# A change to a kernel

A Trainium2 kernel in raw Bass. Each change is traced through the code before it is run; then its result is given, and at the end why.

## The inputs

The reference program's inputs, by name, type and shape:

~~~text
x: float32 [1250, 512]
src: int32 [41250]
dst: int32 [41250]
node_vec1: float32 [1250, 1]
L0_gnn_f_w1: float32 [64, 16]
L0_gnn_f_b1: float32 [16]
L0_gnn_f_w2: float32 [16, 16]
L0_gnn_f_b2: float32 [16]
L0_gnn_s1_w: float32 [4, 16, 512]
L0_gnn_s1_b: float32 [4, 512]
L0_gnn_b1_w: float32 [4, 16, 512]
L0_gnn_b1_b: float32 [4, 512]
L0_gnn_wq: float32 [4, 512, 512]
L0_gnn_bq: float32 [4, 512]
L0_gnn_wk: float32 [4, 512, 512]
L0_gnn_bk: float32 [4, 512]
L0_gnn_wv: float32 [4, 512, 512]
L0_gnn_bv: float32 [4, 512]
L0_gnn_wo: float32 [4, 512, 512]
L0_gnn_bo: float32 [4, 512]
L0_gnn_s2_w: float32 [4, 16, 512]
L0_gnn_s2_b: float32 [4, 512]
L0_gnn_b2_w: float32 [4, 16, 512]
L0_gnn_b2_b: float32 [4, 512]
L0_gnn_m_w1: float32 [4, 512, 512]
L0_gnn_m_b1: float32 [4, 512]
L0_gnn_m_w2: float32 [4, 512, 512]
L0_gnn_m_b2: float32 [4, 512]
L0_mix_Wqkv: float32 [512, 1536]
L0_mix_bqkv: float32 [1536]
L0_mix_Pmat: float32 [64, 256]
L0_mix_Wproj: float32 [512, 512]
L0_mix_bproj: float32 [512]
L0_mix_W1: float32 [512, 1024]
L0_mix_b1: float32 [1024]
L0_mix_W2: float32 [1024, 512]
L0_mix_b2: float32 [512]
L0_mix_g1: float32 [512]
L0_mix_be1: float32 [512]
L0_mix_g2: float32 [512]
L0_mix_be2: float32 [512]
L0_ffn_gate_w: float32 [512, 16]
L0_ffn_gate_b: float32 [16]
L0_ffn_shared_w1: float32 [512, 768]
L0_ffn_shared_b1: float32 [768]
L0_ffn_shared_w2: float32 [384, 512]
L0_ffn_shared_b2: float32 [512]
L0_ffn_shared_act: float32 [5]
L0_ffn_expert_w1: float32 [16, 512, 768]
L0_ffn_expert_b1: float32 [16, 768]
L0_ffn_expert_w2: float32 [16, 384, 512]
L0_ffn_expert_b2: float32 [16, 512]
L0_ffn_expert_act: float32 [16, 5]
~~~

## The kernel

This version passes the check below. Parts that the changes do not touch are left out, as marked.

~~~python
from contextlib import ExitStack
import concourse.bass as bass
from concourse import mybir
F32 = mybir.dt.float32
F16 = mybir.dt.float16
BF16 = mybir.dt.bfloat16
I32 = mybir.dt.int32
U32 = mybir.dt.uint32
ALU = mybir.AluOpType
ACT = mybir.ActivationFunctionType
AX = mybir.AxisListType
ENG = mybir.EngineType
ds = bass.ds
N = 1250
D = 512
P = 125
NT = N // P
KC = D // 128
EPS = 1e-5
NOT_AN_EDGE = -1e30
BANK = 512
SPANS = [(0, 500), (500, 500), (1000, 250)]
GNN_LAYERS = 4
GNN_HEADS = 4
COND = 16
COND_ROWS = COND + 2
PART_PAIRS = [(0, 0), (0, 1), (1, 0), (0, 2), (1, 1), (2, 0)]
FREQ = 32
E_EDGES = 41250
EDGE_TILES = 4
HOT_RING = 8
HOT_DST = 8
EDGE_GROUPS = -(-E_EDGES // (128 * EDGE_TILES))
WINDOW = E_EDGES * P * 11 // (N * 10 * 128 * EDGE_TILES) + 2
MIX_HEADS = 8
MIX_DH = 64
MIX_F = 256
MIX_H = 1024
EXPERTS = 16
FFN_I = 384
IC = FFN_I // 128
SLOT_TILES = (2 * N + EXPERTS * 127) // 128
SLOT_UNROLL = 3
SLOT_ROUNDS = -(-SLOT_TILES // SLOT_UNROLL)
SLOT_COLS_TILES = SLOT_UNROLL * SLOT_ROUNDS
SLOT_TILES_PADDED = SLOT_COLS_TILES + 1
HW_DMAS, SW_DMAS = 24, 8
ROUND = 1.5 * 2.0 ** 23
class Queue:
    def __init__(self, eng, sem, loop):
        self.eng, self.sem, self.loop = eng, sem, loop
        self.count, self.seen = 0, {}
    def did(self, ins):
        ins.then_inc(self.sem, 1)
        self.count += 1
        return (self.sem, self.count)
    def need(self, *done):
        for d in done:
            if d is None:
                continue
            sem, value = d
            if self.seen.get(sem.name, -(1 << 30)) < value:
                self.loop.wait(self.eng, sem, value)
                self.seen[sem.name] = value
class Loop:
    def __init__(self):
        self.before, self.each, self.iteration = {}, {}, 0
    def wait(self, eng, sem, value):
        value = value + self.before.get(sem.name, 0)
        each = self.each.get(sem.name, 0)
        if each:
            eng.wait_ge(sem, self.iteration * each + value)
        elif value > 0:
            eng.wait_ge(sem, value)
class Core:
    def __init__(self, nc, ctx):
        self.nc = nc
        self.loop = Loop()
        mk = lambda name: ctx.enter_context(nc.semaphore(name))
        self.pe = Queue(nc.tensor, mk("pe_done"), self.loop)
# ... lines 81 to 86 left out
        sems = [q.sem for q in self.queues] + self.dma_sems
        self.first = min(s.num for s in sems)
        self.last = max(s.num for s in sems)
        assert self.last - self.first == len(sems) - 1
        self.dma_count = [0] * len(self.dma_sems)
        self.next_dma = 0
# ... lines 93 to 97 left out
    def load(self, out, in_, *after, by=None):
        q = by or self.sp
        q.need(*after)
        n = self.next_dma
        self.next_dma = (n + 1) % HW_DMAS
        q.need((self.dma_sems[n], 16 * self.dma_count[n]))
        q.eng.dma_start(out, in_, allow_slow_non_contiguous=True).then_inc(self.dma_sems[n], 16)
        self.dma_count[n] += 1
        return (self.dma_sems[n], 16 * self.dma_count[n])
# ... lines 107 to 119 left out
    def restart(self):
# ... lines 121 to 123 left out
        for n, c in enumerate(self.sw_count):
            if c:
                self.sp.need((self.sw_sems[n], 16 * c))
        self.nc.all_engine_barrier(sems_to_clear=range(self.first, self.last + 1))
        for q in self.queues:
            q.count, q.seen = 0, {}
# ... lines 130 to 133 left out
    def counted(self):
        n = {q.sem.name: q.count for q in self.queues}
        n.update({sem.name: 16 * c for sem, c in zip(self.dma_sems, self.dma_count)})
        return n
    def count_anew(self):
        for q in self.queues:
            q.count, q.seen = 0, {}
        self.dma_count = [0] * len(self.dma_sems)
        self.next_dma = 0
    def enter_loop(self):
        self.loop.before = self.counted()
        self.count_anew()
        return self.loop.before
    def next_iterations(self, iteration):
        self.loop.each, self.loop.iteration = self.counted(), iteration
        self.count_anew()
        return self.loop.each
    def leave_loop(self, iterations):
        assert self.counted() == self.loop.each
        total = {k: v + iterations * self.loop.each[k] for k, v in self.loop.before.items()}
        since = {k: self.loop.each[k] - v for k, v in total.items()}
        self.loop.before, self.loop.each, self.loop.iteration = {}, {}, 0
        for q in self.queues:
            q.count, q.seen = total[q.sem.name], {}
        self.dma_count = [total[sem.name] // 16 for sem in self.dma_sems]
        return since
    def bank(self):
        b = self.next_bank
        self.next_bank = (b + 1) % self.ring
        self.pe.need(self.bank_free[b])
        return b
def earlier(tokens, counted):
    return {key: [(sem, value - counted.get(sem.name, 0)) for sem, value in group] for key, group in tokens.items()}
def build(nc, a, out):
    with ExitStack() as ctx:
        core = Core(nc, ctx)
        psum = ctx.enter_context(nc.psum_tensor("psum", [128, 8 * BANK], F32))
        ident = ctx.enter_context(nc.sbuf_tensor("ident", [128, 128], F32))
        xn_dram = nc.dram_tensor("xn_scratch", [N, D], F32)
        flag_dram = nc.dram_tensor("flag_scratch", [NT, EDGE_GROUPS], I32)
        window_dram = nc.dram_tensor("window_scratch", [NT, 2], I32)
        core.psum, core.ident = psum, ident
        m = core.pool.did(nc.gpsimd.memset(ident[:], 0.0))
        core.pool.need(m)
        core.pool.did(nc.gpsimd.affine_select(out=ident[:], in_=ident[:], compare_op=ALU.not_equal, fill=1.0,
                                              base=0, pattern=[[-1, 128]], channel_multiplier=1))
        core.restart()
        x = ctx.enter_context(nc.sbuf_tensor("x", [P, NT, D], F32))
        with nc.sbuf_tensor("ln_count", [P, NT, N], F32) as ln_count:
            with nc.sbuf_tensor("cond", [COND_ROWS, N], F32) as cond:
# ... lines 184 to 188 left out
def rows_view(dram):
    return dram[:, :].rearrange("(t p) d -> p t d", p=P)
def layer_norm_rows(nc, core, x, out, stat, mv, rstd, after=(), out_free=()):
# ... lines 192 to 207 left out
class TileNorm:
    def __init__(self, nc, core, x, out, stat, mv, rstd, turn):
        self.nc, self.core, self.x, self.out = nc, core, x, out
        self.stat, self.mv, self.rstd, self.turn = stat, mv, rstd, turn
        self.ready, self.normed = {}, {}
    def tile(self, t, x_done):
        if t < NT:
            self.start(t, x_done)
        if 1 <= t <= NT:
            self.normalise(t - 1)
        if t >= 2:
            self.turn(t - 2, self.normed[t - 2])
    def finish(self):
        self.tile(NT, None)
        self.tile(NT + 1, None)
    def start(self, t, x_done):
        nc, dve, act = self.nc, self.core.dve, self.core.act
        stat, mv, rstd = self.stat, self.mv, self.rstd
        dve.need(x_done)
        s = dve.did(nc.vector.bn_stats(stat[:, t, :], self.x[:, t, :]))
        dve.need(s)
        s = dve.did(nc.vector.bn_aggr(mv[:, t, :], stat[:, t, :]))
        dve.need(s)
        s = dve.did(nc.vector.tensor_scalar(rstd[:, t:t + 1], mv[:, t, 1:2], EPS, None, ALU.add))
        act.need(s)
        self.ready[t] = act.did(nc.scalar.activation(rstd[:, NT + t:NT + t + 1], rstd[:, t:t + 1], ACT.Sqrt))
    def normalise(self, t):
        nc, dve, mv, rstd = self.nc, self.core.dve, self.mv, self.rstd
        dve.need(self.ready[t])
        s = dve.did(nc.vector.reciprocal(rstd[:, t:t + 1], rstd[:, NT + t:NT + t + 1]))
        dve.need(s)
        self.normed[t] = dve.did(nc.vector.tensor_scalar(self.out[:, t, :], self.x[:, t, :], mv[:, t, 0:1],
                                                         rstd[:, t:t + 1], ALU.subtract, ALU.mult))
def turn_tile(nc, core, src, n_chunks, done, width=128):
    pe = core.pe
    pe.need(done)
    b = core.bank()
    for c in range(n_chunks):
        ins = nc.tensor.transpose(core.psum[0:width, b * BANK + c * P:b * BANK + (c + 1) * P],
                                  src[:, c * width:(c + 1) * width], core.ident[0:P, 0:P])
    return b, pe.did(ins)
def turned(core, b, rows=128, n=KC):
    return core.psum[0:rows, b * BANK:b * BANK + n * P].rearrange("p (c n) -> p c n", n=P)
def cols_product(nc, core, w, x, n_out, k_chunks, ready, evacuate):
    pe = core.pe
    for start, width in SPANS:
        pe.need(*ready)
        for o in range(n_out):
            b = core.bank()
            for k in range(k_chunks):
                ins = nc.tensor.matmul(core.psum[0:128, b * BANK:b * BANK + width], w(k, o), x(k, start, width),
                                       start=(k == 0), stop=(k == k_chunks - 1))
            s = pe.did(ins)
            core.bank_free[b] = evacuate(o, start, width, core.psum[0:128, b * BANK:b * BANK + width], s)
def rows_product(nc, core, x, w, k_chunks, ready, evacuate, tile_ready=None):
    pe = core.pe
    for t in range(NT):
        pe.need(*ready)
        if tile_ready:
            pe.need(tile_ready[t])
        b = core.bank()
        acc = core.psum[0:P, b * BANK:b * BANK + D]
        for k in range(k_chunks):
            ins = nc.tensor.matmul(acc, x(k, t * P, P), w(k), start=(k == 0), stop=(k == k_chunks - 1))
        core.bank_free[b] = evacuate(t, acc, pe.did(ins))
def condition(nc, core, a, sb, x, xn_dram, cond):
    pe, dve, act, pool = core.pe, core.dve, core.act, core.pool
    psum = core.psum
# ... lines 276 to 321 left out
        core.bank_free[b] = act.did(nc.scalar.activation(gate[:, start:start + width],
                                                         psum[0:COND, b * BANK:b * BANK + width], ACT.Sigmoid,
                                                         bias=f_b[:, 0:1]))
# ... lines 325 to 337 left out
        core.bank_free[b] = dve.did(nc.vector.tensor_scalar(cond[0:COND, start:start + width],
                                        psum[0:COND, b * BANK:b * BANK + width],
                                        f_b[:, 1:2], None, ALU.add))
# ... lines 341 to 343 left out
def edge_counts(nc, core, a, flag_dram, window_dram, ln_count, x, xn_dram, cond):
    pe, dve, act, pool = core.pe, core.dve, core.act, core.pool
    T, G, W = EDGE_TILES, EDGE_GROUPS, WINDOW
# ... lines 347 to 349 left out
    psum = core.psum
    with ExitStack() as ctx:
        sb = lambda name, shape, dt=F32: ctx.enter_context(nc.sbuf_tensor(name, shape, dt))
# ... lines 353 to 368 left out
        outside_i = sb("outside_i", [NT, G], I32)
        first = sb("first", [NT, 4])
        window_i = sb("window_i", [NT, 2], I32)
        flags = sb("flags", [1, NT * G], I32)
# ... lines 373 to 423 left out
        dve.need(s)
        s = dve.did(nc.vector.tensor_reduce(first[:, 0:1], outside[:], AX.X, ALU.min))
        dve.need(s)
        s = dve.did(nc.vector.tensor_scalar(first[:, 0:1], first[:, 0:1], float(G - W), None, ALU.min))
        dve.need(s)
        s = dve.did(nc.vector.tensor_scalar(first[:, 2:3], first[:, 0:1], float(W), None, ALU.add))
        dve.need(s)
        s = dve.did(nc.vector.tensor_scalar(outside[:], iota_f[:], first[:, 2:3], None, ALU.is_ge))
        dve.need(s)
        s = dve.did(nc.vector.tensor_tensor(outside[:], outside[:], meets_b[:], ALU.mult))
        dve.need(s)
        s = dve.did(nc.vector.tensor_reduce(first[:, 1:2], outside[:], AX.X, ALU.max))
        dve.did(nc.vector.tensor_copy(outside_i[:], outside[:]))
        dve.need(s)
        s = dve.did(nc.vector.tensor_copy(window_i[:], first[:, 0:2]))
        s1 = core.load(flag_dram[:, :], outside_i[:], s)
        s2 = core.load(window_dram[:, :], window_i[:], s)
# ... lines 441 to 446 left out
        def sum_tile(lhs, rhs, bank, first_tile, last_tile):
            for start in range(0, N, BANK):
                width = min(BANK, N - start)
                ins = nc.tensor.matmul(psum[0:P, bank * BANK + start:bank * BANK + start + width], lhs,
                                       rhs[:, start:start + width], start=first_tile, stop=last_tile)
            return ins
        last = {}
        LOTS = W * T // HOT_DST
# ... lines 455 to 531 left out
        for j in range(NT):
            next(conditioning, None)
            dve.need(none_free[j % 2])
            dve.did(nc.vector.tensor_scalar(none[:, j % 2, :], counts[:, j, :], 0.0, NOT_AN_EDGE, ALU.is_equal,
# ... lines 536 to 547 left out
def gnn(nc, core, a, x, cond, ln_count):
    pe, dve, act, pool = core.pe, core.dve, core.act, core.pool
    psum = core.psum
    H = GNN_HEADS
    Q_SCALE = float(128) ** -0.5
    with ExitStack() as ctx:
        sb = lambda name, shape, dt=F32: ctx.enter_context(nc.sbuf_tensor(name, shape, dt))
# ... lines 555 to 575 left out
        def split(src, rest, parts, stacked, which, *after):
            dve.need(*after)
            for n in range(3):
                s = dve.did(nc.vector.tensor_copy(parts[n], src if n == 0 else rest))
                for row, pair in enumerate(PART_PAIRS):
                    if pair[which] == n:
                        copied.append(core.load(stacked[row * COND_ROWS:(row + 1) * COND_ROWS], parts[n], s))
                dve.need(s)
                if n < 2:
                    s = dve.did(nc.vector.tensor_tensor(rest, src if n == 0 else rest, parts[n], ALU.subtract))
                    dve.need(s)
        def weight_rows(name, layer):
            return a[name][ds(layer, 1), :, :].rearrange("l (c p) o -> p (l c) o", p=128)
        def bias_row(name, layer, n=P):
            return a[name][ds(layer, 1), :].rearrange("l o -> (l o)").partition_broadcast(n)
        def load_cond_w(layer, *after):
            got = []
            for n, (wn, bn) in enumerate((("s1_w", "s1_b"), ("b1_w", "b1_b"), ("s2_w", "s2_b"), ("b2_w", "b2_b"))):
                got.append(core.load(cond_w[0:COND, n, :], a["L0_gnn_" + wn][ds(layer, 1), :, :].rearrange(
                    "l c d -> (l c) d"), *after))
                got.append(core.load(cond_w[COND:COND + 1, n, :], a["L0_gnn_" + bn][ds(layer, 1), :]))
            return got
        def split_cond_w(*after):
            flat = v_rows[0:COND_ROWS, :, :].rearrange("p t d -> p (t d)")
            rest = flat[:, 0:4 * D]
            parts = flat[:, 4 * D:10 * D].bitcast(BF16)
            split(cond_w[:].rearrange("p n d -> p (n d)"), rest, [parts[:, n * 4 * D:(n + 1) * 4 * D] for n in range(3)],
                  cond_w_parts[:].rearrange("p n d -> p (n d)"), 1, *after)
        def load_bias_cols(layer, *after):
            return [core.load(bias_cols[:, n, :], a["L0_gnn_" + name][ds(layer, 1), :].rearrange(
                "l (c p) -> p (l c)", p=128), *after) for n, name in enumerate(("bq", "bk", "m_b1"))]
        class Norm:
            def __init__(self, which, got):
                self.which, self.got = which, got
                self.pair, self.ready, self.normed = {}, {}, {}
            def tile(self, t, x_done):
                if t < NT:
                    self.start(t, x_done)
                if 1 <= t <= NT:
                    self.scale(t - 1)
                if t >= 2:
                    self.turn(t - 2)
# ... lines 618 to 633 left out
            def scale(self, t):
                (b0, s0), (b1, s1) = self.pair[t]
                dve.need(self.ready[t], s0)
                r = dve.did(nc.vector.reciprocal(rstd[:, t:t + 1], rstd[:, NT + t:NT + t + 1]))
                core.bank_free[b0] = s = dve.did(nc.vector.scalar_tensor_tensor(
                    v_rows[:, t, :], x[:, t, :], mv[:, t, 0:1], psum[0:P, b0 * BANK:b0 * BANK + D],
                    ALU.subtract, ALU.mult))
                dve.need(r, s, s1)
                core.bank_free[b1] = self.normed[t] = dve.did(nc.vector.scalar_tensor_tensor(
                    v_rows[:, t, :], v_rows[:, t, :], rstd[:, t:t + 1], psum[0:P, b1 * BANK:b1 * BANK + D],
                    ALU.mult, ALU.add))
            def turn(self, t):
                b, s = turn_tile(nc, core, v_rows[:, t, :], KC, self.normed[t])
                act.need(s)
                core.bank_free[b] = act.did(nc.scalar.copy(y_cols[:, :, t * P:(t + 1) * P], turned(core, b)))
            def finish(self):
                self.tile(NT, None)
                self.tile(NT + 1, None)
                return (act.sem, act.count)
# ... lines 653 to 661 left out
        for t in range(NT):
            dve.need(*copied)
            norm.tile(t, None)
        norm.finish()
        core.restart()
        def one_layer(layer, last):
# ... lines 668 to 672 left out
            def to_q(o, start, width, acc, s):
                act.need(s)
                return act.did(nc.scalar.activation(q_cols[:, o, start:start + width], acc, ACT.Identity,
                                                    bias=bias_cols[:, 0, o:o + 1], scale=Q_SCALE))
            def to_k(o, start, width, acc, s):
                dve.need(s)
                return dve.did(nc.vector.tensor_scalar(k_cols[:, o, start:start + width], acc,
                                                       bias_cols[:, 1, o:o + 1], None, ALU.add))
            def to_v(t, acc, s):
                dve.need(s)
                return dve.did(nc.vector.tensor_tensor(v_rows[:, t, :], acc, bias_rows[:, :], ALU.add))
# ... lines 684 to 700 left out
            got_b2 = core.load(bias_rows[:, :], bias_row("L0_gnn_m_b2", layer), x_bo)
            steps = [(h, t) for h in range(H) for t in range(NT)]
            soft = {}
            turn_free = [core.bank_free[3:6]]
# ... lines 705 to 709 left out
            def scores(n):
                nonlocal s_free
                h, t = steps[n]
                u = n % 2
                pe.need(q_done, k_done, s_free)
# ... lines 715 to 729 left out
            def normalise(n, s):
                u = n % 2
                dve.need(s)
                s = dve.did(nc.vector.tensor_scalar(row_max[:, u, 2:3], row_max[:, u, 2:3], 1e-30, None, ALU.max))
                dve.need(s)
                s = dve.did(nc.vector.reciprocal(row_max[:, u, 3:4], row_max[:, u, 2:3]))
                dve.need(s)
                return dve.did(nc.vector.tensor_scalar(prob[:, u, :], prob[:, u, :], row_max[:, u, 3:4], None,
                                                       ALU.mult))
# ... lines 739 to 758 left out
            def weigh(g, part):
                h, t = steps[2 * g]
                b = 6 + g % 2
                pe.need(v_done, *pair_done[g])
# ... lines 763 to 776 left out
            pending = {}
            n_steps = len(steps)
            for n in range(n_steps + 1):
                ready = normalise(n - 1, pending[n - 1]) if n >= 1 else None
# ... lines 781 to 798 left out
            def add_to_x(t, acc, s):
                dve.need(s, x_bo)
                s = dve.did(nc.vector.tensor_tensor(x[:, t, :], x[:, t, :], acc, ALU.add))
                norm.tile(t, s)
                return s
# ... lines 804 to 816 left out
            def to_hidden(o, start, width, acc, s):
                act.need(s)
                return act.did(nc.scalar.activation(k_cols[:, o, start:start + width], acc, ACT.Relu,
                                                    bias=bias_cols[:, 2, o:o + 1]))
# ... lines 821 to 828 left out
            def add_mlp(t, acc, s):
                dve.need(s, x_b2)
                s = dve.did(nc.vector.tensor_tensor(x[:, t, :], x[:, t, :], acc, ALU.add))
                if not last:
                    norm.tile(t, s)
                return s
# ... lines 835 to 842 left out
def performer(nc, core, a, gnn_x, xn_dram):
    pe, dve, act, pool = core.pe, core.dve, core.act, core.pool
    psum = core.psum
    H, DH, F = MIX_HEADS, MIX_DH, MIX_F
    K_SUM_SMALL = 1e-6 * 16.0
    with ExitStack() as ctx:
        sb = lambda name, shape, dt=F32: ctx.enter_context(nc.sbuf_tensor(name, shape, dt))
# ... lines 850 to 882 left out
        def norm_to_cols(which):
            cols_ready = {}
            def turn(t, ready):
                b, s = turn_tile(nc, core, h_rows[:, t, :], KC, ready)
                act.need(s)
                for c in range(KC):
                    ins = nc.scalar.activation(cols[:, c, t * P:(t + 1) * P],
                                               psum[0:128, b * BANK + c * P:b * BANK + (c + 1) * P], ACT.Identity,
                                               bias=gb[:, 2 * which + 1, c:c + 1], scale=gb[:, 2 * which, c:c + 1])
                    core.bank_free[b] = cols_ready[t] = act.did(ins)
            return TileNorm(nc, core, x, h_rows, stat, mv, rstd, turn), cols_ready
        norm, cols_ready = norm_to_cols(0)
        for t in range(NT):
            norm.tile(t, got_x[t])
        norm.finish()
        cs = lambda k, start, width: cols[:, k, start:start + width]
        def to_q(o, start, width, acc, s):
            act.need(s)
            return act.did(nc.scalar.activation(q_cols[:, o, start:start + width], acc, ACT.Identity,
                                                bias=bqk[:, 0, o:o + 1]))
        def to_k(o, start, width, acc, s):
            dve.need(s)
            return dve.did(nc.vector.tensor_scalar(k_cols[:, o, start:start + width], acc, bqk[:, 1, o:o + 1],
                                                   None, ALU.add))
        def to_v(t, acc, s):
            dve.need(s)
            return dve.did(nc.vector.tensor_tensor(v_rows[:, t, :, 0:DH], acc.rearrange("p (h d) -> p h d", d=DH),
                                                   bias_rows[:, 0, :].rearrange("p (h d) -> p h d", d=DH), ALU.add))
# ... lines 911 to 938 left out
        LAG = 2
# ... lines 940 to 942 left out
        core.next_bank = 0
# ... lines 944 to 970 left out
        core.bank_free[6], core.bank_free[7] = free_acc[6], free_acc[7]
# ... lines 972 to 976 left out
        def turn_output(t):
            b, s = turn_tile(nc, core, h_rows[:, t, :], KC, tile_done[t])
            act.need(s)
            core.bank_free[b] = cols_ready[t] = act.did(nc.scalar.copy(cols[:, :, t * P:(t + 1) * P],
                                                                       turned(core, b)))
# ... lines 982 to 1017 left out
        def add_to_x(t, acc, s):
            dve.need(s, x_b)
            return dve.did(nc.vector.tensor_tensor(x[:, t, :], x[:, t, :], acc, ALU.add))
        norm, cols_ready2 = norm_to_cols(1)
        heads_turned = (pe.sem, pe.count)
        def project(t, acc, s):
            dve.need(heads_turned)
            s = add_to_x(t, acc, s)
            norm.tile(t, s)
            return s
# ... lines 1028 to 1036 left out
        def to_hidden(o, start, width, acc, s):
            act.need(s)
            dst = q_cols if o < KC else k_cols
            return act.did(nc.scalar.activation(dst[:, o % KC, start:start + width], acc, ACT.Gelu,
                                                bias=b1[:, o:o + 1]))
# ... lines 1042 to 1053 left out
        def add_all(t, acc, s):
            dve.need(s, x_b)
            return dve.did(nc.vector.tensor_tensor(gnn_x[:, t, :], x[:, t, :], acc, ALU.add))
# ... lines 1057 to 1059 left out
def moe(nc, core, a, x, out):
    pe, dve, act, pool = core.pe, core.dve, core.act, core.pool
    psum = core.psum
    S = SLOT_TILES_PADDED
    xf_dram = nc.dram_tensor("normed_rows", [N, D], F32)
    slot_dram = nc.dram_tensor("slot_nodes", [S * 128, 1], I32)
    expert_dram = nc.dram_tensor("slot_experts", [S, 1], I32)
    param_dram = nc.dram_tensor("swiglu_params", [EXPERTS + 1, 8], F32)
    y_dram = nc.dram_tensor("slot_outputs", [SLOT_UNROLL * SLOT_ROUNDS * 128, D], F32)
    with ExitStack() as ctx:
        sb = lambda name, shape, dt=F32: ctx.enter_context(nc.sbuf_tensor(name, shape, dt))
        weight = sb("m_weight", [P, NT, 2])
        pos = sb("m_pos", [P, 2 * NT], U32)
        slot_node = sb("m_slot_node", [128, S], U32)
        slot_cols = sb("m_slot_cols", [128, KC, SLOT_COLS_TILES * 128])
        slot_expert = sb("m_slot_expert", [1, S], I32)
        with ExitStack() as first:
            sb1 = lambda name, shape, dt=F32: first.enter_context(nc.sbuf_tensor(name, shape, dt))
# ... lines 1078 to 1153 left out
            s = core.load(param_dram[:, :], prm[:], s)
            got_prm = core.load(shared_prm[:], param_dram[EXPERTS, :].partition_broadcast(128), s)
            cols_ready = {}
            def turn(t, ready):
                b, s = turn_tile(nc, core, n_rows[:, t, :], KC, ready)
                act.need(s)
                core.bank_free[b] = cols_ready[t] = act.did(nc.scalar.copy(cols[:, :, t * P:(t + 1) * P],
                                                                           turned(core, b)))
            norm = TileNorm(nc, core, x, n_rows, stat, mv, rstd, turn)
            for t in range(NT):
                norm.tile(t, None)
            norm.finish()
            normed = norm.normed[NT - 1]
            xf_stored = core.load(rows_view(xf_dram), n_rows[:], normed)
            pe.need(*got)
            dve.need(*got, consts)
            for t in range(NT):
                pe.need(cols_ready[t])
                b = core.bank()
                for k in range(KC):
                    ins = nc.tensor.matmul(psum[0:P, b * BANK:b * BANK + EXPERTS], cols[:, k, t * P:(t + 1) * P],
                                           gate_w[:, k, :], start=(k == 0), stop=(k == KC - 1))
                s = pe.did(ins)
                dve.need(s)
                core.bank_free[b] = s = dve.did(nc.vector.tensor_tensor(
                    logit[:, t, :], psum[0:P, b * BANK:b * BANK + EXPERTS], gate_b[:, :], ALU.add))
            logits = s
            gathered = []
            def gather(i, ready):
                pool.need(ready)
                gathered.append(core.indirect(xf_dram[:, :], rows_ring[:, i % NT, :], slot_node[:, i:i + 1],
                                              scatter=False))
            def assign():
                dve.need(logits)
                s = dve.did(nc.vector.tensor_reduce(small[:, :, 0], logit[:], AX.X, ALU.max))
                dve.need(s)
                s = dve.did(nc.vector.tensor_scalar(small[:, :, 0], small[:, :, 0], -1.0, None, ALU.mult))
                act.need(s)
                for t in range(NT):
                    s = act.did(nc.scalar.activation(logit[:, t, :], logit[:, t, :], ACT.Exp, bias=small[:, t, 0:1],
                                                     accum_out=small[:, t, 1:2]))
                dve.need(s)
                s = dve.did(nc.vector.reciprocal(small[:, :, 2], small[:, :, 1]))
                dve.need(s)
                for t in range(NT):
                    s = dve.did(nc.vector.tensor_scalar(logit[:, t, :], logit[:, t, :], small[:, t, 2:3], None, ALU.mult))
                dve.need(s)
                for t in range(NT):
                    s = dve.did(nc.vector.max(top[:, t, :], logit[:, t, :]))
                dve.need(s)
                for t in range(NT):
                    s = dve.did(nc.vector.max_index(top_i[:, t, :], top[:, t, :], logit[:, t, :]))
                dve.need(s)
                s = dve.did(nc.vector.tensor_copy(top_f[:], top_i[:, :, 0:2]))
                s = dve.did(nc.vector.tensor_tensor(small[:, :, 0], top[:, :, 0], top[:, :, 1], ALU.add))
                dve.need(s)
                s = dve.did(nc.vector.reciprocal(small[:, :, 1], small[:, :, 0]))
                dve.need(s)
                for n in range(2):
                    s = dve.did(nc.vector.tensor_tensor(weight[:, :, n], top[:, :, n], small[:, :, 1], ALU.mult))
                dve.need(s)
                for t in range(NT):
                    for n in range(2):
                        s = dve.did(nc.vector.tensor_scalar(pick[:, n, t, :], lane[:, :], top_f[:, t, n:n + 1], None,
                                                            ALU.is_equal))
                dve.need(s)
                s = dve.did(nc.vector.tensor_tensor(member[:], pick[:, 0], pick[:, 1], ALU.add))
                flat = lambda v: v.rearrange("p t e -> p (t e)")
                yield
                pe.need(s, consts)
                b_rank, b_tot = 6, 7
                bank = lambda b, n=NT * EXPERTS, p=P: psum[0:p, b * BANK:b * BANK + n]
                nc.tensor.matmul(bank(b_rank), before[:, :], flat(member[:]), start=True, stop=True)
                s = pe.did(nc.tensor.matmul(bank(b_tot), ones[:, :], flat(member[:]), start=True, stop=True))
                dve.need(s)
                s = dve.did(nc.vector.tensor_reduce(total[:], bank(b_tot).rearrange("p (t e) -> p e t", e=EXPERTS), AX.X,
                                                    ALU.add))
                dve.need(s)
                s = dve.did(nc.vector.tensor_scalar(tiles_of[:, 0, :], total[:], 1.0 / 128, 127.0 / 256, ALU.mult, ALU.add))
                dve.need(s)
                s = dve.did(nc.vector.tensor_scalar(tiles_of[:, 0, :], tiles_of[:, 0, :], ROUND, None, ALU.add))
                dve.need(s)
                s = dve.did(nc.vector.tensor_scalar(tiles_of[:, 0, :], tiles_of[:, 0, :], -ROUND, None, ALU.add))
                dve.need(s)
                s = dve.did(nc.vector.tensor_copy(tiles_of[:, 1, :], tiles_of[:, 0, :]))
                dve.need(s)
                cur, step = 1, 1
                while step < EXPERTS:
                    other = 3 - cur
                    dve.did(nc.vector.tensor_copy(tiles_of[:, other, 0:step], tiles_of[:, cur, 0:step]))
                    s = dve.did(nc.vector.tensor_tensor(tiles_of[:, other, step:], tiles_of[:, cur, step:],
                                                        tiles_of[:, cur, 0:EXPERTS - step], ALU.add))
                    dve.need(s)
                    cur, step = other, 2 * step
                ends = tiles_of[:, cur, :]
                s = dve.did(nc.vector.tensor_tensor(start_of[:, 0, :], ends, tiles_of[:, 0, :], ALU.subtract))
                s2 = dve.did(nc.vector.tensor_scalar(passed[:], tiles_of[0:S, cur, :], slot_id[:, 0:1], None, ALU.is_le))
                dve.need(s, s2)
                s = dve.did(nc.vector.tensor_scalar(start_of[:, 0, :], start_of[:, 0, :], 128.0, None, ALU.mult))
                s2 = dve.did(nc.vector.tensor_reduce(expert_f[:], passed[:], AX.X, ALU.add))
                dve.need(s, s2)
                s2 = dve.did(nc.vector.tensor_scalar(expert_i[:], expert_f[:], float(EXPERTS - 1), None, ALU.min))
                s2 = core.load(expert_dram[:, :], expert_i[:], s2)
                got_e = core.load(slot_expert[:], expert_dram[:, :].rearrange("s a -> (s a)").rearrange(
                    "(a s) -> a s", a=1), s2)
                for t in range(NT):
                    s = dve.did(nc.vector.tensor_tensor(start_of[:, t + 1, :], start_of[:, t, :],
                                                        psum[0:P, b_tot * BANK + t * EXPERTS:b_tot * BANK + (t + 1) * EXPERTS],
                                                        ALU.add))
                    dve.need(s)
                s = dve.did(nc.vector.tensor_tensor(flat(place[:]), bank(b_rank), flat(start_of[:, 0:NT, :]), ALU.add))
                core.bank_free[b_rank] = core.bank_free[b_tot] = s
                dve.need(s)
                for n in range(2):
                    s = dve.did(nc.vector.tensor_tensor(member[:], place[:], pick[:, n], ALU.mult))
                    dve.need(s)
                    s = dve.did(nc.vector.tensor_reduce(pos_f[:, n, :], member[:], AX.X, ALU.add))
                    dve.need(s)
                s = dve.did(nc.vector.tensor_copy(pos[:, :], pos_f[:].rearrange("p n t -> p (n t)")))
                pool.need(s, zeroed)
                scattered = []
                for n in range(2):
                    for t in range(NT):
                        i = n * NT + t
                        scattered.append(core.indirect(slot_dram[:, :], node_id[:, t:t + 1], pos[:, i:i + 1], scatter=True))
                got_s = core.load(slot_rows_i[:], slot_dram[:, :].rearrange("(s p) a -> s (p a)", p=128), *scattered)
                for t in range(NT):
                    for n in range(2):
                        s = dve.did(nc.vector.tensor_scalar(pick[:, n, t, :], pick[:, n, t, :], weight[:, t, n:n + 1],
                                                            None, ALU.mult))
                dve.need(s)
                s = dve.did(nc.vector.tensor_tensor(cw[:], pick[:, 0], pick[:, 1], ALU.add))
                yield
                for t in range(NT):
                    b, s2 = turn_tile(nc, core, cw[:, t, :], 1, s, width=EXPERTS)
                    dve.need(s2)
                    core.bank_free[b] = last = dve.did(nc.vector.tensor_copy(cw_cols[:, t * P:(t + 1) * P],
                                                                             psum[0:EXPERTS, b * BANK:b * BANK + P]))
                pool.need(*got, normed)
                for t in range(NT):
                    x_b = pool.did(nc.gpsimd.tensor_tensor(x[:, t, :], x[:, t, :], shared_b2[:, :], ALU.add))
                pe.need(last)
                for t in range(NT):
                    b = core.bank()
                    s = pe.did(nc.tensor.matmul(psum[0:P, b * BANK:b * BANK + D], cw_cols[:, t * P:(t + 1) * P],
                                                b2[:, :], start=True, stop=True))
                    dve.need(s, x_b)
                    core.bank_free[b] = dve.did(nc.vector.tensor_tensor(x[:, t, :], x[:, t, :],
                                                                        psum[0:P, b * BANK:b * BANK + D], ALU.add))
                yield
                dve.need(got_s)
                s = dve.did(nc.vector.tensor_copy(slot_rows[:], slot_rows_i[:]))
                pe.need(s)
                b = core.bank()
                s = pe.did(nc.tensor.transpose(psum[0:128, b * BANK:b * BANK + S], slot_rows[:, :], core.ident[0:S, 0:S]))
                dve.need(s)
                core.bank_free[b] = dve.did(nc.vector.tensor_copy(slot_node[:], psum[0:128, b * BANK:b * BANK + S]))
                pool.need(core.bank_free[b], xf_stored)
                for i in range(NT):
                    gather(i, None)
                yield
            core.ring = 6
            assignment = assign()
            next(assignment)
            act.need(got_prm, *got_b1)
            dve.need(got_prm)
            q = shared_prm
            free = [None, None]
            n = 0
            for start, width in SPANS:
                for c in range(IC):
                    g_, u_, sg = (scratch[n % 2][:, i, 0:width] for i in range(3))
                    banks = []
                    for half in range(2):
                        b = core.bank()
                        pe.need(got_w1)
                        for k in range(KC):
                            col = c * 256 + half
                            ins = nc.tensor.matmul(psum[0:128, b * BANK:b * BANK + width],
                                                   w1[:, k, col:col + 255:2], cols[:, k, start:start + width],
                                                   start=(k == 0), stop=(k == KC - 1))
                        banks.append((b, pe.did(ins)))
                    act.need(free[n % 2])
                    for half, dst in enumerate((g_, u_)):
                        b, s = banks[half]
                        act.need(s)
                        core.bank_free[b] = act.did(nc.scalar.activation(
                            dst, psum[0:128, b * BANK:b * BANK + width], ACT.Identity, bias=b1[:, half, c:c + 1]))
                        dve.need(core.bank_free[b])
                        s = dve.did(nc.vector.tensor_scalar(dst, dst, q[:, 3 + half:4 + half],
                                                            q[:, 5 + half:6 + half], ALU.min, ALU.max))
                        if half == 0:
                            act.need(s)
                            sig = act.did(nc.scalar.activation(sg, g_, ACT.Sigmoid, scale=q[:, 0:1]))
                    dve.need(sig)
                    s = dve.did(nc.vector.scalar_tensor_tensor(sg, g_, q[:, 1:2], sg, ALU.mult, ALU.mult))
                    dve.need(s)
                    free[n % 2] = dve.did(nc.vector.scalar_tensor_tensor(
                        hidden[:, c, start:start + width], u_, q[:, 2:3], sg, ALU.add, ALU.mult))
                    n += 1
                    if n in (2, 4, 9):
                        next(assignment)
            h_done = (dve.sem, dve.count)
            def add_shared(t, acc, s):
                dve.need(s)
                s = dve.did(nc.vector.tensor_tensor(x[:, t, :], x[:, t, :], acc, ALU.add))
                for i in range(t * SLOT_COLS_TILES // NT, (t + 1) * SLOT_COLS_TILES // NT):
                    turn_slots(i)
                return s
            def turn_slots(i):
                pe.need(gathered[i])
                b = core.bank()
                for c in range(KC):
                    ins = nc.tensor.transpose(psum[0:128, b * BANK + c * 128:b * BANK + (c + 1) * 128],
                                              rows_ring[:, i % NT, c * 128:(c + 1) * 128], core.ident[:, :])
                s = pe.did(ins)
                q = act if i % 2 else dve
                q.need(s, h_done)
                dst = slot_cols[:, :, i * 128:(i + 1) * 128]
                src = psum[0:128, b * BANK:(b + 1) * BANK].rearrange("p (c n) -> p c n", n=128)
                core.bank_free[b] = q.did(nc.scalar.copy(dst, src) if i % 2 else nc.vector.tensor_copy(dst, src))
                if i + NT < SLOT_COLS_TILES:
                    gather(i + NT, s)
            rows_product(nc, core, lambda k, s0, m: hidden[:, k, s0:s0 + m], lambda k: w2[:, k, :], IC,
                         (h_done, got_w2), add_shared)
            core.ring = 8
            core.restart()
        U = SLOT_UNROLL
        loop = ctx.enter_context(ExitStack())
        ring = lambda name, shape: [loop.enter_context(nc.sbuf_tensor(f"{name}{i}", shape, F32)) for i in range(U)]
        ew1 = ring("m_ew1_", [128, KC, 2 * FFN_I])
        ew2 = ring("m_ew2_", [128, IC, D])
        eb1 = ring("m_eb1_", [128, 2 * FFN_I])
        eprm = ring("m_eprm", [128, 8])
        x_cols = ring("m_x_cols", [128, KC, 128])
        h = ring("m_h", [128, 2 * FFN_I])
        gate = ring("m_gate", [128, FFN_I])
        t_cols = ring("m_t_cols", [128, IC, 128])
        TURN_BANK, OUT_BANK = 6, 7
        def expert_of(tile):
            return nc.scalar.value_load(slot_expert[0:1, ds(tile, 1)], min_val=0, max_val=EXPERTS - 1)
        def load_up(e, u, done):
            last["w1", u] = [
                core.load(ew1[u][:], a["L0_ffn_expert_w1"][ds(e, 1), :, :].rearrange("l (c p) o -> p (l c) o", p=128),
                          *done, by=core.act),
                core.load(eb1[u][:], a["L0_ffn_expert_b1"][ds(e, 1), :].rearrange("l o -> (l o)")
                          .partition_broadcast(128), by=core.act),
                core.load(eprm[u][:], param_dram[ds(e, 1), :].rearrange("l o -> (l o)").partition_broadcast(128),
                          by=core.act)]
        def load_down(e, u, done):
            last["w2", u] = [core.load(ew2[u][:], a["L0_ffn_expert_w2"][ds(e, 1), :, :].rearrange(
                "l (c p) o -> p (l c) o", p=128), *done, by=core.act)]
        last = {}
        def done(*key):
            return last.get(key, [])
        def take_x(tile, u):
            act.need(*done("up", u))
            last["x", u] = [act.did(nc.scalar.copy(x_cols[u][:], slot_cols[:, :, ds(tile * 128, 128)]))]
        def up(u, c0, cn):
            base = 2 * u * BANK + c0
            pe.need(*done("x", u), *done("w1", u), *done("bias", u))
            for k in range(KC):
                ins = nc.tensor.matmul(psum[0:128, base:base + cn], x_cols[u][:, k, :], ew1[u][:, k, c0:c0 + cn],
                                       start=(k == 0), stop=(k == KC - 1))
            if c0 + cn == 2 * FFN_I:
                last["up", u] = [pe.did(ins)]
        def swiglu(u):
            q = eprm[u]
            dve.need(*done("up", u), *done("w1", u), *done("stored", u))
            act.need(*done("w1", u), *done("turn", u))
            s = dve.did(nc.vector.tensor_tensor(h[u][:], psum[0:128, 2 * u * BANK:2 * u * BANK + 2 * FFN_I],
                                                eb1[u][:], ALU.add))
            last["bias", u] = [s]
            dve.need(s)
            g_, u_ = h[u][:, 0:2 * FFN_I:2], h[u][:, 1:2 * FFN_I:2]
            s = dve.did(nc.vector.tensor_scalar(g_, g_, q[:, 3:4], q[:, 5:6], ALU.min, ALU.max))
            dve.did(nc.vector.tensor_scalar(u_, u_, q[:, 4:5], q[:, 6:7], ALU.min, ALU.max))
            act.need(s)
            s = act.did(nc.scalar.activation(gate[u][:], g_, ACT.Sigmoid, scale=q[:, 0:1]))
            dve.need(s)
            s = dve.did(nc.vector.scalar_tensor_tensor(gate[u][:], g_, q[:, 1:2], gate[u][:], ALU.mult, ALU.mult))
            dve.need(s)
            last["swiglu", u] = [dve.did(nc.vector.scalar_tensor_tensor(gate[u][:], u_, q[:, 2:3], gate[u][:],
                                                                        ALU.add, ALU.mult))]
        def turn_gate(u):
            pe.need(*done("swiglu", u), *done("turn bank"))
            for c in range(IC):
                ins = nc.tensor.transpose(psum[0:128, TURN_BANK * BANK + c * 128:TURN_BANK * BANK + (c + 1) * 128],
                                          gate[u][:, c * 128:(c + 1) * 128], core.ident[:, :])
            s = pe.did(ins)
            last["turn", u] = [s]
            act.need(s, *done("down", u))
            last["turn bank",] = [act.did(nc.scalar.copy(
                t_cols[u][:], psum[0:128, TURN_BANK * BANK:TURN_BANK * BANK + FFN_I].rearrange("p (c n) -> p c n",
                                                                                             n=128)))]
        def down(u):
            pe.need(*done("turn bank"), *done("out bank"), *done("w2", u))
            for k in range(IC):
                ins = nc.tensor.matmul(psum[0:128, OUT_BANK * BANK:(OUT_BANK + 1) * BANK], t_cols[u][:, k, :],
                                       ew2[u][:, k, :], start=(k == 0), stop=(k == IC - 1))
            last["down", u] = [pe.did(ins)]
        def store(tile, u):
            act.need(*done("down", u), *done("swiglu", u))
            s = act.did(nc.scalar.copy(h[u][:, 0:D], psum[0:128, OUT_BANK * BANK:(OUT_BANK + 1) * BANK]))
            last["out bank",] = [s]
            last["stored", u] = [core.load(y_dram[ds(tile * 128, 128), :], h[u][:, 0:D], s, by=core.act)]
        def experts(it, ends=False):
            for u in range(U):
                v = (u + 1) % U
                more = not ends or u < U - 1
                if not ends:
                    e_down, e_up = expert_of(U * it + u + U), expert_of(U * it + u + 1 + U)
                if more:
                    up(v, 0, BANK)
                turn_gate(u)
                if more:
                    up(v, BANK, 2 * FFN_I - BANK)
                if not ends or u < U - 2:
                    take_x(U * it + u + 2, (u + 2) % U)
                if more:
                    swiglu(v)
                down(u)
                store(U * it + u, u)
                if not ends:
                    load_down(e_down, u, done("down", u))
                    load_up(e_up, v, done("up", v) + done("swiglu", v))
        for u in range(U):
            e = expert_of(u)
            load_up(e, u, ())
            load_down(e, u, ())
        take_x(0, 0)
        take_x(1, 1)
        up(0, 0, BANK)
        up(0, BANK, 2 * FFN_I - BANK)
        swiglu(0)
        load_up(expert_of(U), 0, done("up", 0) + done("swiglu", 0))
        last = earlier(last, core.enter_loop())
        experts(0)
        last = earlier(last, core.next_iterations(None))
        with nc.Fori(1, SLOT_ROUNDS - 1) as it:
            core.loop.iteration = it
            experts(it)
        last = earlier(last, core.leave_loop(SLOT_ROUNDS - 1))
        stored = [s for u in range(U) for s in done("stored", u)]
        experts(SLOT_ROUNDS - 1, ends=True)
        stored += [s for u in range(U) for s in done("stored", u)]
        pool.need(*stored)
        sb = lambda name, shape, dt=F32: loop.enter_context(nc.sbuf_tensor(name, shape, dt))
        back = [sb(f"m_back{i}", [P, D]) for i in range(4)]
        free = [None] * 4
        for i in range(2 * NT):
            n, t = i % 2, i // 2
            j = n * NT + t
            pool.need(free[i % 4])
            s = core.indirect(y_dram[:, :], back[i % 4][:], pos[:, j:j + 1], scatter=False)
            dve.need(s)
            free[i % 4] = s = dve.did(nc.vector.scalar_tensor_tensor(x[:, t, :], back[i % 4][:], weight[:, t, n:n + 1],
                                                                     x[:, t, :], ALU.mult, ALU.add))
            dve.need(s)
            if n == 1:
                core.load(out[t * P:(t + 1) * P, :], x[:, t, :], s)
        core.restart()
_INS = ['x', 'src', 'dst', 'node_vec1', 'L0_gnn_f_w1', 'L0_gnn_f_b1', 'L0_gnn_f_w2', 'L0_gnn_f_b2', 'L0_gnn_s1_w',
        'L0_gnn_s1_b', 'L0_gnn_b1_w', 'L0_gnn_b1_b', 'L0_gnn_wq', 'L0_gnn_bq', 'L0_gnn_wk', 'L0_gnn_bk',
        'L0_gnn_wv', 'L0_gnn_bv', 'L0_gnn_wo', 'L0_gnn_bo', 'L0_gnn_s2_w', 'L0_gnn_s2_b', 'L0_gnn_b2_w',
        'L0_gnn_b2_b', 'L0_gnn_m_w1', 'L0_gnn_m_b1', 'L0_gnn_m_w2', 'L0_gnn_m_b2', 'L0_mix_Wqkv', 'L0_mix_bqkv',
        'L0_mix_Pmat', 'L0_mix_Wproj', 'L0_mix_bproj', 'L0_mix_W1', 'L0_mix_b1', 'L0_mix_W2', 'L0_mix_b2',
        'L0_mix_g1', 'L0_mix_be1', 'L0_mix_g2', 'L0_mix_be2', 'L0_ffn_gate_w', 'L0_ffn_gate_b',
        'L0_ffn_shared_w1', 'L0_ffn_shared_b1', 'L0_ffn_shared_w2', 'L0_ffn_shared_b2', 'L0_ffn_shared_act',
        'L0_ffn_expert_w1', 'L0_ffn_expert_b1', 'L0_ffn_expert_w2', 'L0_ffn_expert_b2', 'L0_ffn_expert_act']
def kernel(**inputs):
    import numpy as _np
    import concourse.bacc as _bacc
    from concourse import mybir as _mybir
    from concourse.bass_utils import run_bass_kernel_spmd as _run
    nc = _bacc.Bacc("TRN2", target_bir_lowering=False, num_devices=1)
    arrays, aps = {}, {}
    for name in _INS:
        v = _np.ascontiguousarray(inputs[name])
        arrays[f"in_{name}"] = v
        aps[name] = nc.dram_tensor(f"in_{name}", v.shape, _mybir.dt.from_np(v.dtype), kind="ExternalInput").ap()
    out = nc.dram_tensor("out_0", (N, D), F32, kind="ExternalOutput").ap()
    build(nc, aps, out)
    r = _run(nc, [arrays], core_ids=[0])
    return r.results[0]["out_0"]
~~~

## The check

Each version is built for the chip and then run in the instruction-level simulator with its race detector on. The run must end, and the outputs must be finite and agree with the reference within bounds. A version can fail by a data race, a semaphore race, a deadlock, NaN or inf, wrong values, a read of memory that it has not written, or a refusal by the build. The simulator fills memory that was never written with NaN and refuses most reads of bytes that still belong to an earlier tile.

## Change 1, to the kernel above

~~~diff
--- before.py
+++ after.py
@@ -1351,14 +1351,19 @@
                     free[n % 2] = dve.did(nc.vector.scalar_tensor_tensor(
                         hidden[:, c, start:start + width], u_, q[:, 2:3], sg, ALU.add, ALU.mult))
                     n += 1
-                    if n in (2, 4, 9):
+                    if n in (2, 4):
                         next(assignment)
             h_done = (dve.sem, dve.count)
+            SLOTS_KNOWN = 2
             def add_shared(t, acc, s):
                 dve.need(s)
                 s = dve.did(nc.vector.tensor_tensor(x[:, t, :], x[:, t, :], acc, ALU.add))
-                for i in range(t * SLOT_COLS_TILES // NT, (t + 1) * SLOT_COLS_TILES // NT):
-                    turn_slots(i)
+                if t == SLOTS_KNOWN:
+                    next(assignment)
+                first, steps = t - SLOTS_KNOWN - 1, NT - SLOTS_KNOWN - 1
+                for i in range(first * SLOT_COLS_TILES // steps, (first + 1) * SLOT_COLS_TILES // steps):
+                    if first >= 0:
+                        turn_slots(i)
                 return s
             def turn_slots(i):
                 pe.need(gathered[i])
~~~

### Trace

1. Hunks, in order.
 - `if n in (2, 4):` drops the resume of `assign()` at n = 9, in the shared gate/up loop.
 - `SLOTS_KNOWN = 2` is a new Python constant.
 - In `add_shared`, `next(assignment)` runs at t == 2. That part touches `slot_rows`, one ring bank, `slot_node`, and gathers 0 to 9 into `rows_ring`.
 - The `turn_slots` schedule changes to `first, steps = t - SLOTS_KNOWN - 1, NT - SLOTS_KNOWN - 1`. It touches the six ring banks, `gathered`, `rows_ring` and `slot_cols`.

2. Resumes of the generator. It has four yields: after `member`, after `cw`, after the b2 products, and after the ten gathers. Resumes come before the loop, at n = 2, at n = 4, and now at t = 2. IC = 3 and three spans give n up to 9, so both remaining loop resumes occur. Four resumes for four yields, no StopIteration; `gather` is defined earlier.

3. Trip counts. SLOT_TILES = (2500 + 2032)//128 = 35, SLOT_ROUNDS = 12, SLOT_COLS_TILES = 36, steps = 7. For t = 0, 1, 2, `first` is -3, -2, -1; the ranges are non-empty over negative numbers, but `if first >= 0:` skips each call. For t = 3..9 the boundaries are 0, 5, 10, 15, 20, 25, 30, 36. All 36 slots are covered once: five per tile, and six (30 to 35) at t = 9. The local name `first` does not replace the outer ExitStack, since the assignment is inside the function.

4. Are gathered rows available before they are read? At t = 2, `for i in range(NT): gather(i, None)` appends tokens 0..9 before slot 0 is turned at t = 3. Each turned slot i appends i + 10 through `gather(i + NT, s)`, so slot 35's token is appended at slot 25 (t = 8). `pe.need(gathered[i])` covers the read, and `s`, the PE completion of slot i's transposes, covers the reuse of its `rows_ring` place. The body of `indirect` is left out and unchanged.

5. Can the late part deadlock? At t = 2 DVE waits for `got_s`, a load after the scatters of the second part, all issued earlier. PE then transposes `slot_rows`, DVE copies to `slot_node`, and Pool gathers after `pool.need(core.bank_free[b], xf_stored)`. None of these waits on a later PE instruction, so PE's wait at t = 3 can be met.

6. Bank at t = 2. `rows_product` holds bank b, and the late part calls `core.bank()` once, giving the next bank. No wrap there. Tile b's token is set only when `evacuate` returns, which matters wherever many banks are taken inside it.

7. Does the ring wrap onto the held bank? `core.ring = 6`. The older split of 36 slots over ten tiles took at most four banks inside one `evacuate`. Now a middle tile, t = 8, takes B for the product, and slots 25..29 take B+1..B+5 (mod 6): exactly six, no wrap. On return, `core.bank_free[B]` is the t = 8 add.

8. Last tile, t = 9. `core.bank()` returns B again; PE waits for the t = 8 add and writes the product there. DVE's `tensor_tensor(x[:, t, :], x[:, t, :], acc, ALU.add)` waits for the product and reads bank B. Slots 30..34 take B+1..B+5. Slot 35 takes B a second time, while `evacuate` has not returned. Its `self.pe.need(self.bank_free[b])` therefore finds the t = 8 add, already seen, and emits no new wait.

9. Does another wait order slot 35's transposes after the t = 9 add? Slots 30..34 wait for the copies of slots 25..29; the DVE ones (26, 28) precede the t = 9 add on DVE, and the others are ACT's. `gathered[30..35]` depend on the PE tokens of slots 20..25. Slot 30's DVE copy follows the add, but no PE instruction waits for it. `h_done` is older still. No path remains: PE writes bank B, columns 0..511, while DVE may still be reading the accumulator there.

10. This is a write after read with no order, in one PSUM bank and the same quadrants. The Trainium skill's PSUM page says a TensorE write and a VectorE read of one bank and quadrant must be kept apart by semaphores, because the hardware does not arbitrate. PE's own order does not help, since the reader is on DVE.

11. Remaining places: slot 35's ACT copy waits for its PE token and `h_done`; `restart` follows. Nothing new in space, operands or uninitialised reads.

12. Weighing. The unordered pair in step 8 exists on every schedule. Wrong values in tile 9 would be only a possible consequence. Forecast: the race detector reports a PSUM data race between the transposes of slot 35 and the last shared add.

Verdict before the run: it fails with a data race (chance of passing: 4 in 100).

### Result

The version failed with a data race.

~~~text
PsumBankConflict: PSUM bank conflict (core 0): PE WRITE(psum) and the earlier DVE READ(psum) both use PSUM bank 4, partitions 0-31, and nothing orders them: the earlier instruction is DVE instruction #3135 and engine PE is only synchronized with DVE instructions through #3134.
Prior Instruction I-12477 : DVE TensorTensor wait:S[pe_done]>=100 out=[dt.float32@x_set+4608:[[5120, 125], [1, 512]]] in=[dt.float32@x_set+4608:[[5120, 125], [1, 512]], dt.float32@psum_set+2048:[[4096, 125], [1, 512]]] op=AluOpType.add  update:S[dve_done]++1
Current Instruction I-12519 :  PE Matmult wait:S[pool_dma_done7]>=112 out=[dt.float32@psum_set+2048:[[4096, 128], [1, 128]]] in=[dt.float32@ident_set:[[128, 128], [1, 128]], dt.float32@m_rows_ring_set+2560:[[5120, 128], [1, 128]]] start_tensor_calc=True stop_tensor_calc=True is_transpose=True tile_size=(128, 128) tile_position=(0, 0) 
~~~

## Trying a fix

Steps 8 and 9 found it: `x_set+4608` is tile 9, `psum_set+2048` bank 4, `m_rows_ring_set+2560` slot 35's place; PE knows DVE to #3134, the add is #3135. Taking slot 35 after `rows_product` returns lets `core.bank()` find the add's token.

~~~diff
--- before.py
+++ after.py
@@ -1362,5 +1362,6 @@
                     next(assignment)
                 first, steps = t - SLOTS_KNOWN - 1, NT - SLOTS_KNOWN - 1
-                for i in range(first * SLOT_COLS_TILES // steps, (first + 1) * SLOT_COLS_TILES // steps):
+                for i in range(first * SLOT_COLS_TILES // steps,
+                               min((first + 1) * SLOT_COLS_TILES // steps, SLOT_COLS_TILES - 1)):
                     if first >= 0:
                         turn_slots(i)
@@ -1382,4 +1383,5 @@
             rows_product(nc, core, lambda k, s0, m: hidden[:, k, s0:s0 + m], lambda k: w2[:, k, :], IC,
                          (h_done, got_w2), add_shared)
+            turn_slots(SLOT_COLS_TILES - 1)
             core.ring = 8
             core.restart()
~~~

Each tile now turns at most five slots inside `add_shared`, which with the product's bank fill the ring of six without a wrap. Slot 35 follows `rows_product`, when `bank_free` of bank 4 holds the last add, so PE waits for it. All 36 slots are still turned once, in order, before `restart`. The left-out body of `indirect` leaves a small risk of a second fault. Chance of passing: 94 in 100.

The patched version passed the check.

The run confirms that the patched version passes; it was not run on a chip. The patch cures the fault: slot 35 stays behind the last product, and its turn now waits for the last add. Apart from turning that slot inside `add_shared`, the change is kept. The `min` holds back one slot only, so with a larger `SLOTS_KNOWN` a tile could again need more than six banks. `indirect` is left out, as the forecast says.

## Why change 1 failed

A bank's token in `bank_free` does not protect a reader issued after the one already recorded there. `rows_product` records the add when `add_shared` returns, so the product's bank plus the banks taken inside the callback may not exceed the ring of six, unless another wait orders PE after the add. The original split took at most four inside it, and never came round to the held bank.

The bank rule is on the Trainium skill's PSUM page: the hardware does not arbitrate, and overlap raises `PSUM_COLLISION`. On hardware the add could read wrong data and the run end with that error if the two overlap in time; the failing version was not run on a chip.

The trace in hindsight. The forecast was right. Step 8 decided it, on the boundaries of step 3 and the six banks of step 7, which hold on a recount. Step 9 closed the indirect paths, and the message bears it out: the last DVE instruction that PE had waited for is likely slot 28's copy, just before the add. Step 4 noted that `indirect` is left out; the message settles that no hidden wait there orders the pair.

To carry over. When a change makes a callback take more ring buffers, and the callback's own buffer is marked free only on return, count the buffers taken in the fullest trip, the last included, and compare the sum plus the held one with the ring size. If it is larger, the reuse needs another wait that orders it after the last use of the held buffer.
